# A change to a kernel

A Trainium2 kernel in Tile. Each change is traced through the code before it is run; then its result is given, and at the end why.

## The inputs

From the reference program:

~~~python
kernel_name = 'mk_cond_resid_d2_seqx_r2_4a87ed'
_drawn_inputs = setup_inputs
def setup_inputs(seed: int=0):
    np.random.seed(seed)
    _w = jnp.asarray
    def _rec_inputs():
        import jax
        import jax.numpy as jnp
        _rk = jax.random.key(seed)
        x = -0.000125 + 0.9999 * jax.random.normal(jax.random.fold_in(_rk, 1), (4, 1024, 512), jnp.float32)
        _lenS = 1024 - jax.random.randint(jax.random.fold_in(_rk, 7), (4,), 0, max(1, 1024 // 4) + 1, jnp.int32)
        _lenS2 = 1024 - jax.random.randint(jax.random.fold_in(_rk, 8), (4,), 0, max(1, 1024 // 4) + 1, jnp.int32)
        cond_1024 = 0.00513981 + 1.0024 * jax.random.normal(jax.random.fold_in(_rk, 11), (4, 512), jnp.float32)
        return (x, cond_1024)
    x, cond_1024 = _rec_inputs()
    def _L0_cond_setup():
        import jax, jax.numpy as jnp
        import numpy as np
        IN_FEATURES = 512
        OUT_FEATURES = 512
        BATCH = 32
        SEQ = 512
        EPS = 1e-08
        key = jax.random.key(seed)
        k1, k2, k3 = jax.random.split(key, 3)
        Efou = jax.random.normal(k1, (BATCH, SEQ, IN_FEATURES), dtype=jnp.float32)
        y = jax.random.normal(k2, (BATCH, IN_FEATURES), dtype=jnp.float32)
        weight = jax.random.normal(k3, (IN_FEATURES, OUT_FEATURES), dtype=jnp.float32)
        return {'Efou': Efou, 'y': y, 'weight': weight}
    _L0_cond_all = _L0_cond_setup()
    _L0_cond_in = {k: v for k, v in _L0_cond_all.items() if k in ('weight',)}
    del _L0_cond_all
    def _L1_cond_setup():
        import jax, jax.numpy as jnp
        import numpy as np
        D, HS, HE, E, K = (512, 1024, 512, 8, 2)
        B, T = (4, 512)
        N_SHARED = 1
        key = jax.random.key(seed)
        ks = jax.random.split(key, 9)
        g = lambda k, shape, s: jax.random.normal(k, shape, jnp.float32) * s
        return {'x': g(ks[0], (B, T, D), 1.0), 't_emb': g(ks[1], (B, D), 1.0), 'router_W': g(ks[2], (2 * D, E), 0.01), 'router_bias': jnp.zeros((E,), jnp.float32), 'w1': g(ks[3], (D, HS), 0.02), 'w3': g(ks[4], (D, HS), 0.02), 'w2': g(ks[5], (HS, D), 0.02), 'W1e': g(ks[6], (E, D, HE), 0.02), 'W2e': g(ks[7], (E, HE, D), 0.02)}
    _L1_cond_all = _L1_cond_setup()
    _L1_cond_in = {k: v for k, v in _L1_cond_all.items() if k in ('router_W', 'router_bias', 'w1', 'w3', 'w2', 'W1e', 'W2e')}
    del _L1_cond_all
    return {'x': x, 'cond_1024': cond_1024, 'L0_cond_weight': _L0_cond_in['weight'], 'L1_cond_router_W': _L1_cond_in['router_W'], 'L1_cond_router_bias': _L1_cond_in['router_bias'], 'L1_cond_w1': _L1_cond_in['w1'], 'L1_cond_w3': _L1_cond_in['w3'], 'L1_cond_w2': _L1_cond_in['w2'], 'L1_cond_W1e': _L1_cond_in['W1e'], 'L1_cond_W2e': _L1_cond_in['W2e']}
def setup_inputs(seed=0):
    import zlib
    import numpy as np
    out = dict(_drawn_inputs(seed))
    spreads = {'L1_cond_router_bias': (0.0, 0.769)}
    factors = {'L1_cond_router_W': 19.985}
    for name, (base, spread) in spreads.items():
        noise = np.random.default_rng([zlib.crc32(name.encode()), seed]).standard_normal(out[name].shape)
        drawn = base * np.exp(spread * noise) if base else spread * noise
        out[name] = jnp.asarray(drawn.astype(out[name].dtype))
    for name, factor in factors.items():
        out[name] = (out[name] * factor).astype(out[name].dtype)
    return out
~~~

## The kernel

This version passes the check below. Lines that stand in the diff are not repeated here, as marked.

~~~python
import math
from contextlib import ExitStack
import concourse.bass as bass
import concourse.tile as tile
# ... lines 5 to 20 stand in the diff
    tc: tile.TileContext,
    x: bass.AP,
    cond: bass.AP,
    w0: bass.AP,
    router_w: bass.AP,
    router_bias: bass.AP,
    w1: bass.AP,
    w3: bass.AP,
    w2: bass.AP,
    w1e: bass.AP,
    w2e: bass.AP,
    out: bass.AP,
):
    nc = tc.nc
# ... lines 35 to 188 stand in the diff
            t_logit[:, b : b + 1, :].to_broadcast([P, NS, E]),
# ... lines 190 to 290 stand in the diff
    "L0_cond_weight",
    "L1_cond_router_W",
    "L1_cond_router_bias",
    "L1_cond_w1",
    "L1_cond_w3",
    "L1_cond_w2",
    "L1_cond_W1e",
    "L1_cond_W2e",
]
_OUTS = [((4, 1024, 512), "float32")]
def kernel(**inputs):
    import numpy as _np
    import concourse.bacc as _bacc
    import concourse.tile as _tile
    from concourse import mybir as _mybir
    from concourse.bass_utils import run_bass_kernel_spmd as _run
    nc = _bacc.Bacc("TRN2", target_bir_lowering=False, num_devices=1)
    arrays, args = {}, []
    for name in _INS:
        a = _np.ascontiguousarray(inputs[name])
        arrays[f"in_{name}_dram"] = a
        args.append(nc.dram_tensor(f"in_{name}_dram", a.shape, _mybir.dt.from_np(a.dtype), kind="ExternalInput").ap())
    for i, (shape, dtype) in enumerate(_OUTS):
        dt = _mybir.dt.from_np(_np.dtype(dtype))
        args.append(nc.dram_tensor(f"out_{i}_dram", shape, dt, kind="ExternalOutput").ap())
    with _tile.TileContext(nc) as tc:
        kernel_body(tc, *args)
    r = _run(nc, [arrays], core_ids=[0])
    got = tuple(r.results[0][f"out_{i}_dram"] for i in range(len(_OUTS)))
    return got[0]
~~~

## The check

Each version is built for the chip and then run in the instruction-level simulator with its race detector on. The run must end, and the outputs must be finite and agree with the reference within bounds. A version can fail by a data race, a semaphore race, a deadlock, NaN or inf, wrong values, a read of memory that it has not written, or a refusal by the build. The simulator fills memory that was never written with NaN and refuses most reads of bytes that still belong to an earlier tile. Tile gives a tile its slot at its first write; tiles of one tag take their slots in the order in which the code first writes them, while other ready work may be reordered; a deadlock over slots is found when the kernel is built. The race detector takes semaphore waits and drains, with what follows from them, as order. Queue order serves between TensorE's matmuls and transposes, except in the row-tile case below; on another engine it does not order a compute instruction's write after an earlier compute instruction's read, whatever the distance. It also counts as data races, when nothing orders them, two engines on one PSUM bank and 32-partition quadrant, reads included; two matmuls from different row tiles of one tiling mode into one bank and quadrant; and two Pool instructions in which different Q7 cores both read or both write the same 16 partitions, the cores being counted from each operand's start partition. A wait on an engine's compute instruction covers its earlier compute instructions. Most reads of SBUF or PSUM bytes last written under another tensor's name are refused, padding included.

## Change 1, to the kernel above

~~~diff
--- before.py
+++ after.py
@@ -5,16 +5,20 @@
 from concourse import mybir
 from concourse._compat import with_exitstack
 from concourse.bass import ds, ts
-from concourse.masks import make_identity
 FP = mybir.dt.float32
+I32 = mybir.dt.int32
+U32 = mybir.dt.uint32
 AF = mybir.ActivationFunctionType
 ALU = mybir.AluOpType
 AX = mybir.AxisListType
 P = 128
+Q = 32
 TB = 512
+GS = 256
 EPS = 1e-8
 DENOM_MIN = 1e-9
 LOWEST = -3.0e38
+TAIL = 2
 @with_exitstack
 def kernel_body(
     ctx: ExitStack,
@@ -35,154 +39,196 @@
     B, S, D = x.shape
     HS = w1.shape[1]
     E, _, HE = w1e.shape
+    N = B * S
     KC = D // P
-    NB = B * S // TB
+    NB = N // TB
     NS = TB // P
+    NT = N // P
     BPB = S // TB
-    NHALF = HS // HE
+    HSC = HS // P
     HC = HE // P
+    SUB = GS // P
+    SEGS = GS // Q
+    NSLOT = 2 * N // GS + E - 1
+    ROWS = NSLOT * GS
+    LINES = ROWS // Q
     scale = 1.0 / math.sqrt(D)
     third = 1.0 / 3.0
-    x_r = x.rearrange("b (c s p) d -> (b c) p s d", s=NS, p=P)
-    out_r = out.rearrange("b (c s p) d -> (b c) p s d", s=NS, p=P)
+    early = NB - TAIL
+    x_f = x.rearrange("b s d -> (b s) d")
+    out_f = out.rearrange("b s d -> (b s) d")
+    ctx.enter_context(tc.manual_schedule())
     const = ctx.enter_context(tc.tile_pool(name="const", bufs=1))
-    resid = ctx.enter_context(tc.tile_pool(name="resid", bufs=1))
-    wpool = ctx.enter_context(tc.tile_pool(name="wpool", bufs=2))
-    hpool = ctx.enter_context(tc.tile_pool(name="hpool", bufs=2))
-    tmp = ctx.enter_context(tc.tile_pool(name="tmp", bufs=2))
+    big = ctx.enter_context(tc.tile_pool(name="big", bufs=early))
+    keep = ctx.enter_context(tc.tile_pool(name="keep", bufs=TAIL))
+    shw = ctx.enter_context(tc.tile_pool(name="shw", bufs=1))
+    dram = ctx.enter_context(tc.tile_pool(name="dram", bufs=1, space=bass.MemoryType.DRAM))
     ps_a = ctx.enter_context(tc.tile_pool(name="ps_a", bufs=4, space=bass.MemoryType.PSUM))
     ps_b = ctx.enter_context(tc.tile_pool(name="ps_b", bufs=4, space=bass.MemoryType.PSUM))
     def bank_a(name):
         return ps_a.tile([P, TB], FP, tag="a", name=name)
     def bank_b(name):
         return ps_b.tile([P, TB], FP, tag="b", name=name)
-    cond_sb = const.tile([B, D], FP, name="cond_sb")
-    nc.sync.dma_start(out=cond_sb, in_=cond)
-    w0_sb = wpool.tile([P, KC, D], FP, tag="w3", name="w0_sb")
-    nc.sync.dma_start(out=w0_sb, in_=w0.rearrange("(k p) o -> p k o", p=P))
-    rw_sb = const.tile([P, 2 * KC, E], FP, name="rw_sb")
-    nc.sync.dma_start(out=rw_sb, in_=router_w.rearrange("(k p) e -> p k e", p=P))
+    x1_d = dram.tile([N, D], FP, name="x1_d")
+    ys_d = dram.tile([ROWS, D], FP, name="ys_d")
+    base_d = dram.tile([early * TB, D], FP, name="base_d")
+    tok_d = dram.tile([ROWS, 1], I32, name="tok_d")
+    x1_segs = x1_d.rearrange("n (g c) -> (n g) c", c=P)
+    def rows_to_features(eng, tile_ap, dram_2d):
+        v = dram_2d.rearrange("(g k j) o -> g j k o", g=KC, k=KC, j=Q)
+        for g in range(KC):
+            eng.dma_start(out=tile_ap[ts(g, Q)], in_=v[g])
+    def load_segments(eng, tile_ap, dram_rows):
+        v = dram_rows.rearrange("(q i) (g c) -> g i q c", i=Q, c=P)
+        for g in range(KC):
+            eng.dma_start(out=tile_ap[ts(g, Q)], in_=v[g])
+    def store_segments(eng, dram_rows, tile_ap):
+        v = dram_rows.rearrange("(q i) (g c) -> g i q c", i=Q, c=P)
+        for g in range(KC):
+            eng.dma_start(out=v[g], in_=tile_ap[ts(g, Q)])
+    idx = [const.tile([P, NT], I32, name=f"idx{i}") for i in range(2)]
+    gate = [const.tile([P, NT], FP, name=f"gate{i}") for i in range(2)]
+    owner = const.tile([1, NSLOT], I32, name="owner")
+    toks = const.tile([P, LINES], I32, name="toks")
+    rw_sb = const.tile([P, 2, KC, E], FP, name="rw_sb")
     bias_sb = const.tile([P, E], FP, name="bias_sb")
-    nc.sync.dma_start(out=bias_sb, in_=router_bias.partition_broadcast(P))
-    acc, xT = [], []
-    for blk in range(NB):
-        a = resid.tile([P, NS, D], FP, tag=f"acc{blk}", name=f"acc{blk}")
-        nc.gpsimd.dma_start(out=a, in_=x_r[blk])
-        acc.append(a)
-        xT.append(resid.tile([P, KC, TB], FP, tag=f"xT{blk}", name=f"xT{blk}"))
-    def load_unit(u):
-        wa = wpool.tile([P, KC, HE], FP, tag="wa", name=f"wa{u}")
-        wb = wpool.tile([P, HC, D], FP, tag="wb", name=f"wb{u}")
-        wg = None
-        if u < NHALF:
-            wg = wpool.tile([P, KC, HE], FP, tag="w3", name=f"wg{u}")
-            cols = ts(u, HE)
-            first, second = w1[:, cols], w2[cols, :]
-            nc.sync.dma_start(out=wg, in_=w3[:, cols].rearrange("(k p) h -> p k h", p=P))
-        else:
-            first, second = w1e[u - NHALF], w2e[u - NHALF]
-        nc.sync.dma_start(out=wa, in_=first.rearrange("(k p) h -> p k h", p=P))
-        nc.sync.dma_start(out=wb, in_=second.rearrange("(k p) d -> p k d", p=P))
-        return wa, wg, wb
-    ident = const.tile([P, P], FP, name="ident")
-    make_identity(nc, ident)
-    falling = const.tile([P, NB * NS, E], FP, name="falling")
-    for e in range(E):
-        nc.gpsimd.memset(falling[:, :, e : e + 1], float(E - e))
-    condT = const.tile([P, KC, B], FP, name="condT")
-    ysT = const.tile([P, KC, B], FP, name="ysT")
-    ys2 = const.tile([P, KC, B], FP, name="ys2")
+    score = const.tile([P, NT, E], FP, name="score")
+    dmod = const.tile([P, KC * B], FP, name="dmod")
+    t_logit = const.tile([P, B, E], FP, name="t_logit")
+    w1_sb = shw.tile([P, KC, HS], FP, name="w1_sb")
+    w3_sb = shw.tile([P, KC, HS], FP, name="w3_sb")
+    w2_sb = shw.tile([P, HSC, D], FP, name="w2_sb")
+    lin_ctx = ctx.enter_context(ExitStack())
+    lin0 = lin_ctx.enter_context(tc.tile_pool(name="lin0", bufs=1))
+    lseg = lin_ctx.enter_context(tc.tile_pool(name="lseg", bufs=3))
+    lin = lin_ctx.enter_context(tc.tile_pool(name="lin", bufs=2))
+    cond_sb = lin0.tile([B, D], FP, name="cond_sb")
+    cond_p = lin0.tile([B, KC, P], FP, name="cond_p")
+    ident4 = lin0.tile([B, B], FP, name="ident4")
+    w0_sb = lin0.tile([P, KC, D], FP, name="w0_sb")
+    condT = lin0.tile([P, KC, B], FP, name="condT")
+    ysT = lin0.tile([P, KC, B], FP, name="ysT")
+    ys2 = lin0.tile([P, KC, B], FP, name="ys2")
+    var = lin0.tile([P, KC * B], FP, name="var")
+    newt = lin0.tile([P, KC * B], FP, name="newt")
+    prod = lin0.tile([P, KC, B, E], FP, name="prod")
+    segs, xTs, x1T = {}, {}, {}
+    def load_x(eng, blk):
+        segs[blk] = lseg.tile([P, TB // Q, P], FP, tag="seg", name=f"seg{blk}")
+        load_segments(eng, segs[blk], x_f[ts(blk, TB)])
+    nc.gpsimd.dma_start(out=cond_sb, in_=cond)
+    rows_to_features(nc.sync, w0_sb, w0)
+    load_x(nc.scalar, 0)
+    nc.gpsimd.memset(ident4, 0.0)
+    nc.gpsimd.affine_select(
+        out=ident4, in_=ident4, compare_op=ALU.not_equal, fill=1.0, base=0, pattern=[[-1, B]], channel_multiplier=1
+    )
+    ones = const.tile([P, 2 * P], FP, name="ones")
+    nc.gpsimd.memset(ones, 1.0)
+    for r in range(2):
+        rows_to_features(nc.gpsimd, rw_sb[:, r], router_w[ts(r, D)])
+    nc.gpsimd.dma_start(out=bias_sb, in_=router_bias.partition_broadcast(P))
+    load_x(nc.sync, 1)
+    nc.vector.tensor_copy(
+        cond_p.rearrange("b k (g j) -> b g k j", g=KC), cond_sb.rearrange("b (g k j) -> b g k j", g=KC, k=KC)
+    )
     pc = bank_b("pc")
     for k in range(KC):
-        nc.tensor.transpose(pc[:, ds(k * B, B)], cond_sb[:, ts(k, P)], ident[:B, :B])
+        nc.tensor.transpose(pc[:, ds(k * B, B)], cond_p[:, k], ident4)
     nc.vector.tensor_copy(condT, pc[:, : KC * B].rearrange("p (k b) -> p k b", b=B))
     nc.vector.tensor_scalar(ysT, condT, scale, None, ALU.mult)
     nc.vector.tensor_tensor(ys2, ysT, ysT, ALU.mult)
-    w0sq = hpool.tile([P, KC, D], FP, tag="h", name="w0sq")
-    nc.vector.tensor_tensor(w0sq, w0_sb, w0_sb, ALU.mult)
-    pd = bank_b("pd")
-    for oc in range(KC):
+    before = const.tile([P, P], FP, name="before")
+    nc.gpsimd.memset(before, 0.0)
+    nc.gpsimd.affine_select(
+        out=before, in_=before, compare_op=ALU.is_ge, fill=1.0, base=0, pattern=[[-1, P]], channel_multiplier=1
+    )
+    falling = const.tile([P, NT, E], FP, name="falling")
+    for e in range(E):
+        nc.gpsimd.memset(falling[:, :, e : e + 1], float(E - e))
+    steps = const.tile([P, NSLOT], FP, name="steps")
+    nc.gpsimd.iota(steps, pattern=[[1, NSLOT]], base=0, channel_multiplier=0, allow_small_or_imprecise_dtypes=True)
+    token = const.tile([P, NT], I32, name="token")
+    nc.gpsimd.iota(token, pattern=[[P, NT]], base=0, channel_multiplier=1)
+    part = const.tile([P, 1], FP, name="part")
+    for g in range(KC):
+        nc.gpsimd.memset(part[ts(g, Q)], float(g))
+    nc.gpsimd.memset(toks, 0)
+    nc.gpsimd.dma_start(out=tok_d.rearrange("(p c) o -> p (c o)", p=P), in_=toks[:, : ROWS // P])
+    def by_chunk(ap):
+        return ap.rearrange("p (g k j) -> p k g j", g=KC, k=KC)
+    def new_wm(b):
+        return lin.tile([P, KC, KC, P], FP, tag="wm", name=f"wm{b}")
+    def modulate(wm, b, k):
+        nc.vector.tensor_scalar(
+            wm[:, k].rearrange("p k (g j) -> p k g j", g=KC),
+            by_chunk(w0_sb[:, k, :]),
+            ysT[:, k, b : b + 1],
+            None,
+            ALU.mult,
+        )
+    def new_xT(blk):
+        xTs[blk] = lin.tile([P, KC, TB], FP, tag="xT", name=f"xT{blk}")
+    def turn_x(blk, k):
+        nc.vector.transpose(xTs[blk][:, k, :], segs[blk][:, :, ts(k, Q)])
+    w0sq = keep.tile([P, KC, KC, P], FP, tag="keep", name="w0sq")
+    wms = {0: new_wm(0)}
+    new_xT(0)
+    for k in range(KC):
+        modulate(wms[0], 0, k)
+        turn_x(0, k)
+        nc.scalar.activation(
+            w0sq[:, k].rearrange("p k (g j) -> p k g j", g=KC), by_chunk(w0_sb[:, k, :]), AF.Square
+        )
+    for k in range(KC):
+        nc.vector.tensor_tensor(
+            prod[:, k],
+            condT[:, k, :].unsqueeze(2).to_broadcast([P, B, E]),
+            rw_sb[:, 1, k, :].unsqueeze(1).to_broadcast([P, B, E]),
+            ALU.mult,
+        )
+    def norm():
+        pd = bank_b("pd")
+        for oc in range(KC):
+            for k in range(KC):
+                nc.tensor.matmul(
+                    pd[:, ds(oc * B, B)], lhsT=w0sq[:, k, oc, :], rhs=ys2[:, k, :], start=(k == 0), stop=(k == KC - 1)
+                )
+        pt = bank_b("pt")
         for k in range(KC):
             nc.tensor.matmul(
-                pd[:, ds(oc * B, B)],
-                lhsT=w0sq[:, k, ts(oc, P)],
-                rhs=ys2[:, k, :],
+                pt[:, : B * E],
+                lhsT=ones[:, :P],
+                rhs=prod[:, k].rearrange("p b e -> p (b e)"),
                 start=(k == 0),
                 stop=(k == KC - 1),
             )
-    var = const.tile([P, KC * B], FP, name="var")
-    dmod = const.tile([P, KC * B], FP, name="dmod")
-    newt = const.tile([P, KC * B], FP, name="newt")
-    nc.vector.tensor_scalar(var, pd[:, : KC * B], EPS, None, ALU.add)
-    nc.scalar.activation(newt, var, AF.Sqrt)
-    nc.vector.reciprocal(dmod, newt)
-    nc.vector.tensor_tensor(newt, dmod, dmod, ALU.mult)
-    nc.vector.tensor_tensor(newt, newt, var, ALU.mult)
-    nc.vector.tensor_scalar(newt, newt, -0.5, 1.5, ALU.mult, ALU.add)
-    nc.vector.tensor_tensor(dmod, dmod, newt, ALU.mult)
-    condB = hpool.tile([P, KC, B, P], FP, tag="h", name="condB")
-    for k in range(KC):
-        nc.vector.tensor_copy(condB[:, k], condT[:, k, :].unsqueeze(2).to_broadcast([P, B, P]))
-    pt = bank_b("pt")
-    for b in range(B):
-        for k in range(KC):
-            nc.tensor.matmul(
-                pt[:, ds(b * E, E)],
-                lhsT=condB[:, k, b, :],
-                rhs=rw_sb[:, KC + k, :],
-                start=(k == 0),
-                stop=(k == KC - 1),
-            )
-    t_logit = const.tile([P, B, E], FP, name="t_logit")
-    nc.vector.tensor_copy(t_logit, pt[:, : B * E].rearrange("p (b e) -> p b e", e=E))
-    score = const.tile([P, NB * NS, E], FP, name="score")
-    def modulated(b):
-        wm = hpool.tile([P, KC, D], FP, tag="h", name=f"wm{b}")
-        for k in range(KC):
-            nc.vector.tensor_scalar(wm[:, k, :], w0_sb[:, k, :], ysT[:, k, b : b + 1], None, ALU.mult)
-        return wm
-    def x_transpose(blk):
-        for k in range(KC):
-            pb = bank_b(f"pxt{blk}_{k}")
-            for s in range(NS):
-                nc.tensor.transpose(pb[:, ts(s, P)], acc[blk][:, s, ts(k, P)], ident)
-            nc.scalar.copy(xT[blk][:, k, :], pb)
-    def linear(blk, wm):
+        nc.vector.tensor_scalar(var, pd[:, : KC * B], EPS, None, ALU.add)
+        nc.scalar.activation(newt, var, AF.Sqrt)
+        nc.vector.reciprocal(dmod, newt)
+        nc.vector.tensor_tensor(newt, dmod, dmod, ALU.mult)
+        nc.vector.tensor_tensor(newt, newt, var, ALU.mult)
+        nc.vector.tensor_scalar(newt, newt, -0.5, 1.5, ALU.mult, ALU.add)
+        nc.vector.tensor_tensor(dmod, dmod, newt, ALU.mult)
+        nc.vector.tensor_copy(t_logit, pt[:, : B * E].rearrange("p (b e) -> p b e", e=E))
+    def residual(blk, oc, pa):
         b = blk // BPB
-        pas = []
-        for oc in range(KC):
-            pa = bank_a(f"pl{blk}_{oc}")
-            for k in range(KC):
-                nc.tensor.matmul(
-                    pa,
-                    lhsT=wm[:, k, ts(oc, P)],
-                    rhs=xT[blk][:, k, :],
-                    start=(k == 0),
-                    stop=(k == KC - 1),
-                )
-            pas.append(pa)
-        for oc in range(KC):
-            nc.vector.scalar_tensor_tensor(
-                xT[blk][:, oc, :],
-                pas[oc],
-                dmod[:, ds(oc * B + b, 1)],
-                xT[blk][:, oc, :],
-                ALU.mult,
-                ALU.add,
-            )
-    def route_and_turn(blk):
+        nc.vector.scalar_tensor_tensor(
+            x1T[blk][:, oc, :], pa, dmod[:, ds(oc * B + b, 1)], xTs[blk][:, oc, :], ALU.mult, ALU.add
+        )
+    def route(blk):
         b = blk // BPB
         pr = bank_b(f"pr{blk}")
         for s in range(NS):
             for k in range(KC):
                 nc.tensor.matmul(
                     pr[:, ds(s * E, E)],
-                    lhsT=xT[blk][:, k, ts(s, P)],
-                    rhs=rw_sb[:, k, :],
+                    lhsT=x1T[blk][:, k, ts(s, P)],
+                    rhs=rw_sb[:, 0, k, :],
                     start=(k == 0),
                     stop=(k == KC - 1),
                 )
-        logit = tmp.tile([P, NS, E], FP, tag="logit", name=f"logit{blk}")
+        logit = lin.tile([P, NS, E], FP, tag="logit", name=f"logit{blk}")
         nc.vector.tensor_tensor(
             logit,
             pr[:, : NS * E].rearrange("p (s e) -> p s e", e=E),
@@ -190,101 +236,363 @@
             ALU.add,
         )
         nc.scalar.activation(score[:, ts(blk, NS), :], logit, AF.Sigmoid)
-        for s in range(NS):
-            pb = bank_b(f"px1{blk}_{s}")
+    def turn_back(blk):
+        back = lin.tile([P, TB // Q, P], FP, tag="back", name=f"back{blk}")
+        for k in range(KC):
+            nc.vector.transpose(back[:, :, ts(k, Q)], x1T[blk][:, k, :])
+        store_segments(nc.sync, x1_d[ts(blk, TB)], back)
+    for blk in range(NB):
+        b = blk // BPB
+        if blk >= early:
+            x1T[blk] = keep.tile([P, KC, TB], FP, tag="keep", name=f"x1T{blk}")
+        else:
+            x1T[blk] = big.tile([P, KC, TB], FP, tag="big", name=f"x1T{blk}")
+        pas = [bank_a(f"pl{blk}_{oc}") for oc in range(KC)]
+        def product(oc, k):
+            nc.tensor.matmul(
+                pas[oc], lhsT=wms[b][:, k, oc, :], rhs=xTs[blk][:, k, :], start=(k == 0), stop=(k == KC - 1)
+            )
+        if blk == 0:
             for k in range(KC):
-                nc.tensor.transpose(pb[:, ts(k, P)], xT[blk][:, k, ts(s, P)], ident)
-            nc.scalar.copy(acc[blk][:, s, :], pb)
-    units = [load_unit(0)]
-    wm = modulated(0)
-    x_transpose(0)
-    for blk in range(NB):
-        linear(blk, wm)
+                for oc in range(KC):
+                    product(oc, k)
+            norm()
         if blk + 1 < NB:
-            x_transpose(blk + 1)
-            if (blk + 1) % BPB == 0:
-                wm = modulated((blk + 1) // BPB)
-        route_and_turn(blk)
-    NT = NB * NS
-    sel = const.tile([P, NT, E], FP, name="sel")
-    hit = const.tile([P, NT, E], FP, name="hit")
-    one = const.tile([P, NT, E], FP, name="one")
-    two = const.tile([P, NT, E], FP, name="two")
-    gate = const.tile([P, NT, E], FP, name="gate")
-    top = const.tile([P, NT], FP, name="top")
-    den = const.tile([P, NT], FP, name="den")
-    live = const.tile([P, NT], FP, name="live")
+            new_xT(blk + 1)
+        if (blk + 1) % BPB == 0 and blk + 1 < NB:
+            wms[b + 1] = new_wm(b + 1)
+        for oc in range(KC):
+            if blk > 0:
+                for k in range(KC):
+                    product(oc, k)
+            if blk + 1 < NB:
+                turn_x(blk + 1, oc)
+                if (blk + 1) % BPB == 0:
+                    modulate(wms[b + 1], b + 1, oc)
+            residual(blk, oc, pas[oc])
+        if blk + 2 < NB:
+            load_x(nc.sync, blk + 2)
+        if blk > 0:
+            route(blk - 1)
+            turn_back(blk - 1)
+        if blk == 1:
+            rows_to_features(nc.sync, w1_sb, w1)
+        if blk == 2:
+            rows_to_features(nc.sync, w3_sb, w3)
+        if blk == 3:
+            nc.sync.dma_start(out=w2_sb, in_=w2.rearrange("(k p) d -> p k d", p=P))
     def wide(v):
         return v.unsqueeze(2).to_broadcast([P, NT, E])
+    later = {}
+    rt_ctx = ctx.enter_context(ExitStack())
+    def row_tile(name):
+        return later["row"].tile([P, D], FP, tag="row", name=name)
+    def open_pools():
+        lin_ctx.close()
+        for name, bufs in (("hpool", 3), ("tmp", 2), ("row", 18)):
+            later[name] = ctx.enter_context(tc.tile_pool(name=name, bufs=bufs))
+        rt = rt_ctx.enter_context(tc.tile_pool(name="rt", bufs=1))
+        for name in ("sel", "hit", "one", "two"):
+            later[name] = rt.tile([P, NT, E], FP, name=name)
+        for name in ("picked", "run"):
+            later[name] = rt.tile([P, E, NT], FP, name=name)
+        for name in ("top", "den", "live", "half"):
+            later[name] = rt.tile([P, NT], FP, name=name)
+        for name in ("cnt", "shift", "ns", "upto"):
+            later[name] = rt.tile([P, E], FP, name=name)
+        later["last"] = rt.tile([P, E + 1], FP, name="last")
+        later["full"] = rt.tile([P, E, N // GS], FP, name="full")
+        later["edge"] = rt.tile([P, N // GS], FP, name="edge")
+        later["own"] = rt.tile([P, NSLOT, E], FP, name="own")
+        later["ownf"] = rt.tile([P, NSLOT], FP, name="ownf")
+        later["high"] = rt.tile([P, NT], I32, name="high")
+        later["low"] = rt.tile([P, NT], I32, name="low")
+        later["addr"] = [rt.tile([P, NT], I32, name=f"addr{i}") for i in range(2)]
+        later["toks_raw"] = rt.tile([P, LINES], I32, name="toks_raw")
     def pick(onehot):
+        sel, hit, top = later["sel"], later["hit"], later["top"]
         nc.vector.tensor_reduce(top, sel, AX.X, ALU.max)
         nc.vector.tensor_tensor(hit, sel, wide(top), ALU.is_equal)
         nc.vector.tensor_tensor(hit, hit, falling, ALU.mult)
         nc.vector.tensor_reduce(top, hit, AX.X, ALU.max)
         nc.vector.tensor_tensor(onehot, falling, wide(top), ALU.is_equal)
-    def gates():
-        nc.vector.tensor_tensor(
-            sel, score, bias_sb.unsqueeze(1).to_broadcast([P, NT, E]), ALU.add
-        )
-        pick(one)
+    def pick_first():
+        nc.vector.tensor_tensor(later["sel"], score, bias_sb.unsqueeze(1).to_broadcast([P, NT, E]), ALU.add)
+        pick(later["one"])
+    def pick_second():
+        one, two, sel = later["one"], later["two"], later["sel"]
         nc.vector.scalar_tensor_tensor(sel, one, LOWEST, sel, ALU.mult, ALU.add)
         pick(two)
-        nc.vector.tensor_tensor(one, one, two, ALU.add)
-        nc.vector.tensor_tensor(two, one, score, ALU.mult)
-        nc.vector.tensor_reduce(den, two, AX.X, ALU.add)
+    def count():
+        one, two, picked, run, last, cnt = (later[n] for n in ("one", "two", "picked", "run", "last", "cnt"))
+        nc.vector.tensor_tensor(picked.rearrange("p e t -> p t e"), one, two, ALU.add)
+        nc.vector.tensor_tensor_scan(
+            run.rearrange("p e t -> p (e t)"), ones, picked.rearrange("p e t -> p (e t)"), 0.0, ALU.mult, ALU.add
+        )
+        nc.vector.memset(last[:, 0:1], 0.0)
+        nc.vector.tensor_copy(last[:, 1:].unsqueeze(2), run[:, :, NT - 1 : NT])
+        nc.vector.tensor_tensor(cnt, last[:, 1:], last[:, :E], ALU.subtract)
+    def across():
+        pp = ps_b.tile([P, TB], FP, tag="b", name="pp")
+        later["pp"] = pp
+        nc.tensor.matmul(pp[:, :E], lhsT=before, rhs=later["cnt"], start=True, stop=True)
+        nc.tensor.matmul(pp[:, ds(E, E)], lhsT=ones[:, :P], rhs=later["cnt"], start=True, stop=True)
+    def slots_of_experts():
+        pp, cnt, shift, last, edge, full, ns, upto, own, ownf = (
+            later[n] for n in ("pp", "cnt", "shift", "last", "edge", "full", "ns", "upto", "own", "ownf")
+        )
+        nc.vector.tensor_tensor(shift, pp[:, :E], last[:, :E], ALU.subtract)
+        nc.vector.tensor_copy(cnt, pp[:, ds(E, E)])
+        nc.vector.tensor_scalar(edge, steps[:, : N // GS], float(GS), None, ALU.mult)
+        nc.vector.tensor_tensor(
+            full,
+            cnt.unsqueeze(2).to_broadcast([P, E, N // GS]),
+            edge.unsqueeze(1).to_broadcast([P, E, N // GS]),
+            ALU.is_gt,
+        )
+        nc.vector.tensor_reduce(ns, full, AX.X, ALU.add)
+        nc.vector.tensor_tensor_scan(upto, ones[:, :E], ns, 0.0, ALU.mult, ALU.add)
+        nc.vector.tensor_tensor(
+            own,
+            steps.unsqueeze(2).to_broadcast([P, NSLOT, E]),
+            upto.unsqueeze(1).to_broadcast([P, NSLOT, E]),
+            ALU.is_ge,
+        )
+        nc.vector.tensor_reduce(ownf, own, AX.X, ALU.add)
+        nc.vector.tensor_scalar(owner, ownf[0:1, :], float(E - 1), None, ALU.min)
+    def positions():
+        run, picked, shift, upto, ns, hit, top = (
+            later[n] for n in ("run", "picked", "shift", "upto", "ns", "hit", "top")
+        )
+        nc.vector.tensor_tensor(upto, upto, ns, ALU.subtract)
+        nc.vector.scalar_tensor_tensor(shift, upto, float(GS), shift, ALU.mult, ALU.add)
+        nc.vector.tensor_tensor(run, run, picked, ALU.subtract)
+        nc.vector.tensor_tensor(run, run, shift.unsqueeze(2).to_broadcast([P, E, NT]), ALU.add)
+        for onehot, i in ((later["one"], 0), (later["two"], 1)):
+            nc.vector.tensor_tensor(hit, onehot, run.rearrange("p e t -> p t e"), ALU.mult)
+            nc.vector.tensor_reduce(top, hit, AX.X, ALU.add)
+            nc.vector.tensor_copy(idx[i], top)
+    def addresses():
+        high, low = later["high"], later["low"]
+        for i in range(2):
+            nc.vector.tensor_scalar(high, idx[i], 5, None, ALU.arith_shift_right)
+            nc.vector.tensor_scalar(low, idx[i], Q - 1, None, ALU.bitwise_and)
+            nc.vector.scalar_tensor_tensor(later["addr"][i], low, float(LINES), high, ALU.mult, ALU.add)
+    def gates():
+        hit, den, live, top, half = (later[n] for n in ("hit", "den", "live", "top", "half"))
+        for onehot, g in ((later["one"], gate[0]), (later["two"], gate[1])):
+            nc.vector.tensor_tensor(hit, onehot, score, ALU.mult)
+            nc.vector.tensor_reduce(g, hit, AX.X, ALU.add)
+        nc.vector.tensor_tensor(den, gate[0], gate[1], ALU.add)
         nc.vector.tensor_scalar(live, den, DENOM_MIN, None, ALU.is_gt)
         nc.vector.tensor_scalar(den, den, DENOM_MIN, None, ALU.add)
         nc.vector.reciprocal(top, den)
         nc.vector.tensor_tensor(top, top, live, ALU.mult)
-        nc.vector.tensor_scalar(live, live, -0.5, 0.5, ALU.mult, ALU.add)
-        nc.vector.tensor_tensor(gate, two, wide(top), ALU.mult)
-        nc.vector.tensor_tensor(one, one, wide(live), ALU.mult)
-        nc.vector.tensor_tensor(gate, gate, one, ALU.add)
-        nc.vector.tensor_scalar(gate, gate, third, None, ALU.mult)
-    def first_products(w, blk, name):
-        ps = bank_a(name)
+        nc.vector.tensor_scalar(half, live, -0.5, 0.5, ALU.mult, ALU.add)
+        for g in gate:
+            nc.vector.tensor_tensor(g, g, top, ALU.mult)
+            nc.vector.tensor_tensor(g, g, half, ALU.add)
+            nc.vector.tensor_scalar(g, g, third, None, ALU.mult)
+    scatters = []
+    def scatter():
+        for t in range(NT):
+            for i in range(2):
+                ins = nc.gpsimd.indirect_dma_start(
+                    out=tok_d,
+                    out_offset=bass.IndirectOffsetOnAxis(ap=later["addr"][i][:, t : t + 1].bitcast(U32), axis=0),
+                    in_=token[:, t : t + 1],
+                    in_offset=None,
+                    bounds_check=ROWS - 1,
+                )
+                for other in scatters:
+                    tc.declare_no_dep(ins.ins, other.ins, reason="positions are distinct")
+                scatters.append(ins)
+    def read_tokens():
+        raw = later["toks_raw"]
+        v = tok_d.rearrange("(i l) o -> i (l o)", i=Q)
+        for g in range(KC):
+            nc.sync.dma_start(out=raw[ts(g, Q)], in_=v)
+    def segment_index():
+        nc.vector.tensor_scalar(toks, later["toks_raw"], float(KC), part, ALU.mult, ALU.add)
+    held = {}
+    def fetch_row(t, rows_d):
+        held[t] = row_tile(f"row{t}")
+        nc.sync.dma_start(out=held[t], in_=rows_d[ts(t, P)])
+    class Shared:
+        py = {}
+        def __init__(self, blk, hc):
+            self.blk, self.hc = blk, hc
+        def products(self):
+            blk, hc = self.blk, self.hc
+            if hc == 0:
+                self.py[blk] = [bank_b(f"ps{blk}_{s}") for s in range(NS)]
+            p1 = bank_a(f"p1_{blk}_{hc}")
+            for k in range(KC):
+                nc.tensor.matmul(
+                    p1, lhsT=w1_sb[:, k, ts(hc, P)], rhs=x1T[blk][:, k, :], start=(k == 0), stop=(k == KC - 1)
+                )
+            p3 = bank_a(f"p3_{blk}_{hc}")
+            for k in range(KC):
+                nc.tensor.matmul(
+                    p3, lhsT=w3_sb[:, k, ts(hc, P)], rhs=x1T[blk][:, k, :], start=(k == 0), stop=(k == KC - 1)
+                )
+            self.p1, self.p3 = p1, p3
+        def activate(self):
+            blk, hc = self.blk, self.hc
+            act = later["tmp"].tile([P, TB], FP, tag="act", name=f"act{blk}_{hc}")
+            nc.scalar.activation(act, self.p1, AF.Silu)
+            self.h = later["hpool"].tile([P, TB], FP, tag="h", name=f"h{blk}_{hc}")
+            nc.vector.tensor_tensor(self.h, act, self.p3, ALU.mult)
+        def first(self):
+            self.products()
+            self.activate()
+        def second(self):
+            blk, hc = self.blk, self.hc
+            for s in range(NS):
+                nc.tensor.matmul(
+                    self.py[blk][s],
+                    lhsT=self.h[:, ts(s, P)],
+                    rhs=w2_sb[:, hc, :],
+                    start=(hc == 0),
+                    stop=(hc == HSC - 1),
+                )
+            if blk < early and HSC - 1 > hc >= HSC - 1 - NS:
+                fetch_row(blk * NS + hc - (HSC - 1 - NS), x1_d)
+            if hc == HSC - 1:
+                for s in range(NS):
+                    t = blk * NS + s
+                    r = held.pop(t)
+                    nc.vector.scalar_tensor_tensor(r, self.py[blk][s], third, r, ALU.mult, ALU.add)
+                    if blk < early:
+                        nc.scalar.dma_start(out=base_d[ts(t, P)], in_=r)
+                    else:
+                        nc.sync.dma_start(out=out_f[ts(t, P)], in_=r)
+    weights, rows, xg = {}, {}, {}
+    def fetch_weights(j):
+        ev = nc.values_load(owner[0:1, j : j + 1], engines=[mybir.EngineType.SP], min_val=0, max_val=E - 1)
+        wa = big.tile([P, KC, HE], FP, tag="big", name=f"wa{j}")
+        wb = big.tile([P, HC, D], FP, tag="big", name=f"wb{j}")
+        va = w1e.rearrange("e (g k j) h -> e g j k h", g=KC, k=KC, j=Q)
+        for g in range(KC):
+            nc.sync.dma_start(out=wa[ts(g, Q)], in_=va[ds(ev, 1), g][0])
+        nc.sync.dma_start(out=wb, in_=w2e.rearrange("e (k p) d -> e p k d", p=P)[ds(ev, 1)][0])
+        weights[j] = (wa, wb)
+    def gather_rows(j):
+        seg = later["xseg"].tile([P, SEGS, P], FP, tag="xseg", name=f"xseg{j}")
+        for q in range(SEGS):
+            c = j * SEGS + q
+            nc.gpsimd.indirect_dma_start(
+                out=seg[:, q, :],
+                out_offset=None,
+                in_=x1_segs,
+                in_offset=bass.IndirectOffsetOnAxis(ap=toks[:, c : c + 1].bitcast(U32), axis=0),
+                bounds_check=N * KC - 1,
+            )
+        rows[j] = seg
+    def turn_rows(j):
+        xg[j] = later["xg"].tile([P, KC, GS], FP, tag="xg", name=f"xg{j}")
         for k in range(KC):
-            nc.tensor.matmul(
-                ps, lhsT=w[0][:, k, ts(w[1], P)], rhs=xT[blk][:, k, :], start=(k == 0), stop=(k == KC - 1)
+            nc.vector.transpose(xg[j][:, k, :], rows[j][:, :, ts(k, Q)])
+    class Slot:
+        def __init__(self, j):
+            self.j = j
+        def first(self):
+            j = self.j
+            if j + 1 < NSLOT:
+                turn_rows(j + 1)
+            self.h = later["hs"].tile([P, HC, GS], FP, tag="hs", name=f"hs{j}")
+            per = TB // GS
+            for hp in range(HC // per):
+                ph = ps_a.tile([P, per, GS], FP, tag="a", name=f"ph{j}_{hp}")
+                for i in range(per):
+                    for k in range(KC):
+                        nc.tensor.matmul(
+                            ph[:, i],
+                            lhsT=weights[j][0][:, k, ts(hp * per + i, P)],
+                            rhs=xg[j][:, k, :],
+                            start=(k == 0),
+                            stop=(k == KC - 1),
+                        )
+                nc.scalar.activation(self.h[:, ts(hp, per), :], ph, AF.Gelu)
+            if j + 3 < NSLOT:
+                gather_rows(j + 3)
+        def second(self):
+            j = self.j
+            for s in range(SUB):
+                py = bank_b(f"py{j}_{s}")
+                for hc in range(HC):
+                    nc.tensor.matmul(
+                        py, lhsT=self.h[:, hc, ts(s, P)], rhs=weights[j][1][:, hc, :], start=(hc == 0), stop=(hc == HC - 1)
+                    )
+                r = row_tile(f"yr{j}_{s}")
+                nc.vector.tensor_copy(r, py)
+                nc.scalar.dma_start(out=ys_d[ds(j * GS + s * P, P)], in_=r)
+            if j + 3 < NSLOT:
+                fetch_weights(j + 3)
+    picks = {}
+    def gather_picks(t):
+        fetch_row(t, base_d if t < early * NS else x1_d)
+        picks[t] = [row_tile(f"y{t}_{i}") for i in range(2)]
+        for i in range(2):
+            nc.gpsimd.indirect_dma_start(
+                out=picks[t][i],
+                out_offset=None,
+                in_=ys_d,
+                in_offset=bass.IndirectOffsetOnAxis(ap=idx[i][:, t : t + 1].bitcast(U32), axis=0),
+                bounds_check=ROWS - 1,
             )
-        return ps
-    def stage1(u, blk):
-        wa, wg, _ = units[u]
-        h = hpool.tile([P, HC, TB], FP, tag="h", name=f"h{u}_{blk}")
-        for hc in range(HC):
-            p1 = first_products((wa, hc), blk, f"p1_{u}_{blk}_{hc}")
-            if wg is None:
-                nc.scalar.activation(h[:, hc, :], p1, AF.Gelu)
-            else:
-                p3 = first_products((wg, hc), blk, f"p3_{u}_{blk}_{hc}")
-                act = tmp.tile([P, TB], FP, tag="act", name=f"act{u}_{blk}_{hc}")
-                nc.scalar.activation(act, p1, AF.Silu)
-                nc.vector.tensor_tensor(h[:, hc, :], act, p3, ALU.mult)
-        return h
-    def stage2(u, blk, h):
-        wb = units[u][2]
-        for s in range(NS):
-            py = bank_b(f"py_{u}_{blk}_{s}")
-            for hc in range(HC):
-                nc.tensor.matmul(
-                    py, lhsT=h[:, hc, ts(s, P)], rhs=wb[:, hc, :], start=(hc == 0), stop=(hc == HC - 1)
-                )
-            t = blk * NS + s
-            weight = third if u < NHALF else gate[:, t, u - NHALF : u - NHALF + 1]
-            nc.vector.scalar_tensor_tensor(
-                acc[blk][:, s, :], py, weight, acc[blk][:, s, :], ALU.mult, ALU.add
-            )
-            if u == NHALF + E - 1:
-                nc.sync.dma_start(out=out_r[blk][:, s, :], in_=acc[blk][:, s, :])
-    jobs = [(u, blk) for u in range(NHALF + E) for blk in range(NB)]
-    h = stage1(*jobs[0])
-    gates()
-    for i, (u, blk) in enumerate(jobs):
-        if blk == 0 and u + 1 < NHALF + E:
-            units.append(load_unit(u + 1))
-        ahead = stage1(*jobs[i + 1]) if i + 1 < len(jobs) else None
-        stage2(u, blk, h)
-        h = ahead
+    def add_picks(t):
+        for i, y in enumerate(picks.pop(t)):
+            nc.vector.scalar_tensor_tensor(held[t], y, gate[i][:, t : t + 1], held[t], ALU.mult, ALU.add)
+        if t < early * NS:
+            nc.sync.dma_start(out=out_f[ts(t, P)], in_=held.pop(t))
+    def open_slot_pools():
+        rt_ctx.close()
+        for name, bufs in (("hs", 2), ("xg", 2), ("xseg", 3)):
+            later[name] = ctx.enter_context(tc.tile_pool(name=name, bufs=bufs))
+    units = [Shared(blk, hc) for blk in range(early) for hc in range(HSC)]
+    units += [Slot(j) for j in range(NSLOT)]
+    late = len(units)
+    units += [Shared(blk, hc) for blk in range(early, NB) for hc in range(HSC)]
+    tasks = {u: [] for u in range(len(units))}
+    for u, work in (
+        (1, [pick_first]),
+        (2, [pick_second]),
+        (3, [count]),
+        (5, [across, slots_of_experts]),
+        (6, [positions]),
+        (7, [addresses, scatter]),
+        (9, [gates]),
+        (3 * HSC, [lambda: fetch_weights(0)]),
+        (3 * HSC + 1, [read_tokens]),
+        (3 * HSC + 3, [segment_index, open_slot_pools]),
+        (3 * HSC + 4, [lambda: gather_rows(0)]),
+        (4 * HSC, [lambda: gather_rows(1)]),
+        (4 * HSC + 1, [lambda: fetch_weights(1)]),
+        (5 * HSC, [lambda: gather_rows(2)]),
+        (5 * HSC + 4, [lambda: turn_rows(0)]),
+        (early * HSC, [lambda: fetch_weights(2)]),
+    ):
+        tasks[u] += work
+    share = early * NS // TAIL
+    for blk in range(early, NB):
+        at = late + (blk - early) * HSC
+        mine = [blk * NS + s for s in range(NS)] + [(blk - early) * share + i for i in range(share)]
+        for i, t in enumerate(mine):
+            u = at + 1 + i * (HSC - 2) // len(mine)
+            tasks[u].append(lambda t=t: gather_picks(t))
+            tasks[u + 1].insert(0, lambda t=t: add_picks(t))
+    units[0].products()
+    route(NB - 1)
+    turn_back(NB - 1)
+    open_pools()
+    units[0].activate()
+    for u in range(1, len(units)):
+        units[u].first()
+        units[u - 1].second()
+        for task in tasks[u]:
+            task()
+    units[-1].second()
 _INS = [
     "x",
     "cond_1024",
~~~

### Trace

1. The diff in order.
   - Constants: adds Q=32, GS=256, TAIL=2, I32 and U32. Derived values: N=4096, NB=8, NT=32, HSC=8, SUB=2, SEGS=8, NSLOT=39, ROWS=9984, LINES=312, early=6.
   - `tc.manual_schedule()` is entered, and the pools become `big` (6), `keep` (2), `shw`, DRAM, `ps_a` and `ps_b` (4 banks each).
   - DRAM tiles `x1_d`, `ys_d`, `base_d`, `tok_d` are new.
   - The linear phase moves to VectorE 32x32 transposes with `segs`, `xTs`, `x1T` and `back`.
   - Routing moves to sorted slots: `pick_first` to `gates`, `scatter`, `read_tokens`, `segment_index`.
   - The work becomes `Shared` and `Slot` units with `tasks` placed by unit number.
   - Pools are closed and reopened by `open_pools` and `open_slot_pools`.

2. SBUF in the first phase, per partition.
   - `shw` 3x16384 = 49152; `big` 6x8192 = 49152; `keep` 16384.
   - `lseg` 24576; `lin` 2x(3x8192+128) = 49408.
   - `lin0` about 13152, from w0_sb 8192, two cond tiles of 2048, prod 512 and small ones; `const` about 6300.
   - Sum: about 208124 bytes, against about 208 KiB = 212992 usable by the Trainium skill's SBUF page. It fits by some 4.8 KB.
   - Later, `lin0`, `lseg` and `lin` give back about 87 KB, while `hpool`, `tmp`, `row` take 47104 and `rt` about 11 KB; `hs`, `xg`, `xseg` take 28672 after `rt` closes. Space closes.

3. Does the feature permutation agree everywhere? `rows_to_features` puts feature g*128+k*32+j on partition g*32+j, chunk k. `load_segments` puts token q*32+i, columns g*128+c, on partition g*32+i. Transposing `segs[:, :, ts(k, Q)]` block by block gives partition g*32+j, free q*32+i, which is the same feature order. `wm` and `w0sq` reorder output columns by `by_chunk`, so output chunk oc, partition g*32+j matches too. `cond_p` applies the same order before its transposes. `w2` and `w2e` keep the plain order, as their contraction runs over hidden units, and their output columns are untouched. Consistent.

4. Slots of `keep` and `big`. `w0sq` takes one `keep` slot and ends in `norm()` at block 0; x1T6 and x1T7 then take the two slots. `big` holds x1T0 to x1T5. `fetch_weights(0)` at u=24 needs two slots: x1T0 and x1T1 were last read by units 7 and 15, whose `first()` ran at u=7 and u=15. `fetch_weights(1)` at u=33 needs x1T2 and x1T3, last read at u=23 and u=31. `fetch_weights(2)` at u=48 needs x1T4 and x1T5, last read at u=39 and u=47. Then `fetch_weights(j + 3)` follows the last matmul of slot j. No cycle in these tags.

5. Token order. A position pos goes to address (pos & 31)*312 + (pos >> 5), and `read_tokens` reads row i, column l at i*312+l, so toks[i, l] is position l*32+i. `tok_d` is zero-filled first from `toks[:, :78]`, 128*78 = 9984 rows, so padding positions gather token 0 with defined bytes. `before` is 1 where column exceeds partition, giving an exclusive prefix across partitions. `ones` has 256 columns for a 256-long scan. Largest NSLOT use: the sum of ceilings is at most 32+7 = 39. Indices stay in bounds.

6. PSUM at the start of the units. `units[0].products()` calls `bank_b` four times for ps0_0 to ps0_3, then writes p1_0_0 and p3_0_0 in `ps_a`. Does `route(NB - 1)` then starve on tag "b"? The ps0 tiles have no slot yet, since the first write comes in `second()`; pr7 is written before them and read by VectorE. That place closes.

7. Unit loop, first trips. At u=1: `units[1].first()` uses two tag "a" banks, then `units[0].second()` writes ps0_0, ps0_1, ps0_2, ps0_3 with `start=(hc == 0)`. Those are four tiles of tag "b", and `ps_b` has `bufs=4`. Earlier tag "b" tiles are spent. From here all four slots belong to ps0.

8. When do these four slots come back? Each ps0_s accumulates through `stop=(hc == HSC - 1)`, that is hc=7, and is read by `nc.vector.scalar_tensor_tensor(r, self.py[blk][s], third, r, ...)` under `if hc == HSC - 1`. `units[7].second()` runs at u=8. No slot of tag "b" is free from u=1 until those reads at u=8.

9. Is a fifth tag "b" tile written in between? `tasks[5]` holds `across` and `slots_of_experts`. `across` has `pp = ps_b.tile([P, TB], FP, tag="b", name="pp")` followed by `nc.tensor.matmul(pp[:, :E], lhsT=before, ...)`. That is the first write of pp, in code order after `units[4].second()` at u=5, with ps0_0 to ps0_3 open after only hc=0..4. It needs a slot of a tag with none free.

10. Could the scheduler let the rest of ps0 go ahead? The remaining matmuls for hc=5, 6, 7 do not depend on pp for data, so free reordering could have freed the slots. But the whole body runs under `ctx.enter_context(tc.manual_schedule())`, which by its name keeps the written order; TensorE then meets pp's matmul before the hc=5 matmuls. The wait for a slot needs VectorE's reads at u=8, these need TensorE's hc=7 matmuls, and these stand behind pp's matmul on the same engine. The Trainium skill states that matmuls start and complete in program order. VectorE stalls too, as `slots_of_experts` reads pp.

11. Does tag "a" have the same trouble? `Shared.first` takes p1 and p3, released by activation and multiply of the same unit, so two units fit in four banks. Only tag "b" is overfull. In later blocks the four ps tiles are again exactly four, with no extra tile; `Slot.second` uses py tiles read at once.

12. Other places, briefly. The 64 scatters declared independent go to distinct rows. The handling of their joint wait by `read_tokens` rests on the builder; the deadlock is met ahead of it. `base_d` rows for t < 24 are written before their late `fetch_row`; `ys_d` is written whole by 39 slots. None of these arises before the block at u=5.

13. Weighing: the pp tile needs a fifth bank of a four-bank tag while all four carry open accumulations whose end lies later on the same in-order engine. It is certain in written order, and a slot deadlock is found at the build. The only escape would be reordering despite the manual schedule. The forecast is a deadlock over `ps_b` slots at `across`.

Verdict before the run: it deadlocks (chance of passing: 4 in 100).

### Result

The version deadlocked.

~~~text
DeadlockException: Deadlock detected!
Tile pp_916 (needed by I-917, InstMatmult from kernel.py::338) is waiting for a slot of tag 'b' of pool 'ps_b' (bufs=4); all of that tag's slots are held by ps0_0_719, ps0_1_720, ps0_2_721, ps0_3_722.
If the tiles on a line above must be live at the same time, raise bufs= for their tag or give some of them another tag.
  line 624, in kernel: with _tile.TileContext(nc) as tc:
~~~

## Trying a fix

Step 9 found this: the message's pp_916, needed by I-917, asks for tag 'b' of ps_b (bufs=4), held by ps0_0_719 to ps0_3_722. A repair needs a bank outside those accumulations; ps_a, whose tiles are soon released, supplies it.

~~~diff
--- before.py
+++ after.py
@@ -334,5 +334,5 @@
         nc.vector.tensor_tensor(cnt, last[:, 1:], last[:, :E], ALU.subtract)
     def across():
-        pp = ps_b.tile([P, TB], FP, tag="b", name="pp")
+        pp = bank_a("pp")
         later["pp"] = pp
         nc.tensor.matmul(pp[:, :E], lhsT=before, rhs=later["cnt"], start=True, stop=True)
~~~

At u=5 the tiles p1_0_4 and p3_0_4 have their reads in the earlier activate(), so pp can take one of their slots without waiting on later work. Its own reads follow in slots_of_experts, before unit 7 needs that bank again. PSUM stays at eight banks. The remaining risk is a fault hidden behind the build stop, such as a Pool race at the part memsets or around the scatters; passing remains more likely. Chance of passing: 83 in 100.

The patched version passed the check.

The run confirms that the order of the units now builds and that the check finds no second fault behind the stop; the patched version was not run on a chip. The patch cures the fault. The later `p1` and `p3` tiles share four banks with `pp` until `slots_of_experts` has read it. By the count of slots, moving `across` and the tasks that depend on it so that `across` and `slots_of_experts` stand at u=8 would be another place. From u=9 to u=15 the tiles ps1_0 to ps1_3 hold all four slots of tag "b" again.

## Why change 1 failed

The deciding rule is the slot count of a tag, given by `bufs` in the code: a tile that needs one more slot can wait only for reads that do not themselves wait behind it. Before the change, `gates` ran no matmul, and `stage2` ended and read each `py` before it opened the next, so an extra tile in that tag would have found a slot.

On a chip. The build stops while the instructions are being ordered, so no program exists and nothing reaches a chip.

The trace in hindsight. The forecast was right, by the right cause. Steps 8 to 10 decided it. Step 10 took the meaning of `tc.manual_schedule()` from its name; the result fits written order.

Step 12 left the wait of `read_tokens` on the scatters to the builder; the patched version keeps those lines and passes the check.

To carry over. When an extra tile is put into a manually ordered stretch, count the tiles of its tag that are already written and still have a use later in the written order, against the tag's `bufs`.
